# Selective state-space layer followed by gated feed-forward blocks, eight token tiles

A Trainium2 kernel in raw Bass, and a series of changes to it. Each change is traced through the code, then its result is given.

The kernel walks eight tiles of 512 tokens, two per sequence, in unrolled bodies from -1 to 8; body `i` scans tile `i` while it prepares tile `i + 1` and finishes tile `i - 1`. Each body has 64 slots, one per scan unit, and `PLAN` lays the dense matmuls over these slots in three PSUM banks of `ring`. PE spreads the time steps into `p_dt`, ScalarE turns them into decays, VectorE runs `tensor_tensor_scan` into `h_s`, and Pool and VectorE share the drive products in `bt_s`. SP loads tokens, weights, drive rows and the copies of `xb_s` that form `b_s`. All ordering between engines is by counting semaphores, with DMA increments of 16 and compute increments of 1.

## The inputs

The reference program's inputs, by name, type and shape:

~~~text
L0_attn_hidden_states: float32 [4, 1024, 256]
L0_attn_in_proj_w: float32 [768, 256]
L0_attn_dt_proj_w: float32 [256, 128]
L0_attn_dt_proj_b: float32 [256]
L0_attn_A_log: float32 [256, 32]
L0_attn_D_param: float32 [256]
L0_attn_out_proj_w: float32 [256, 256]
L0_attn_gate_w: float32 [704, 256]
L0_attn_up_w: float32 [704, 256]
L0_attn_down_w: float32 [256, 704]
L0_attn_norm1_w: float32 [256]
L0_attn_norm2_w: float32 [256]
L0_ffn_W1: float32 [1024, 256]
L0_ffn_W2: float32 [256, 1024]
L0_ffn_W3: float32 [1024, 256]
~~~

## The kernel

This version passes the check below. Parts that the changes do not touch are left out, as marked.

~~~python
from contextlib import ExitStack
import concourse.bass as bass
from concourse import mybir
F32 = mybir.dt.float32
F32R = mybir.dt.float32r
ALU = mybir.AluOpType
ACT = mybir.ActivationFunctionType
P = 128
D = 256
KD = D // P
SEQ = 1024
T = 512
SUB = T // P
TILES = 4 * SEQ // T
NS = 32
GH = 4
UH = 32
U = 2 * UH
FF = 704
GB = 5
H = 1024
HB = H // P
EPS = 1e-5
LAST = TILES - 1
PAIRS = U // 2
POOL_PAIRS = [0, 3, 5, 8, 11, 13, 16, 19, 21, 24, 27, 29]
DVE_PAIRS = [k for k in range(PAIRS) if k not in POOL_PAIRS]
RUN = 4
AHEAD = 3
LEAD = 3
B_SLOT = 30
def made(pairs, k):
    return sum(p <= k for p in pairs)
DT_BANK = [u % 3 for u in range(U - 1)] + [1]
DT_GAP = [4, 2] + [3] * (U - 3) + [2]
def unit_channel(u):
    j = u % UH
    return 8 * (j % 4) + j // 4
PRE = {"uT", "dtr", "xb", "dtp0", "dtp1", "c0"}
MID = {"z", "c1"}
PLAN = [
    ("c1", 0, 2, 0, 0), ("uT", 0, 4, 1, 2), ("uT", 1, 4, 2, 2), ("xb", 0, 2, 2, 2), ("out", 0, 4, 3, 4),
    ("out", 1, 4, 4, 5), ("z", 0, 2, 6, 8), ("z", 1, 2, 7, 9), ("dtr", 0, 2, 10, 10), ("hT", 0, 4, 11, 11),
    ("hT", 1, 4, 11, 11), ("gate", 0, 2, 12, 12), ("gate", 1, 2, 12, 12), ("up", 0, 2, 13, 15),
    ("gate", 2, 2, 15, 15), ("up", 1, 2, 15, 16), ("gate", 3, 2, 15, 19), ("up", 2, 2, 17, 19),
# ... lines 46 to 49 left out
    ("w1", 4, 2, 45, 45), ("w1", 5, 2, 45, 47), ("w3", 4, 2, 48, 48), ("w1", 6, 2, 49, 50), ("w3", 5, 2, 51, 51),
    ("w3", 6, 2, 51, 51), ("w1", 7, 2, 52, 52), ("dtp1", 0, 1, 53, 54), ("w3", 7, 2, 53, 53),
    ("w2", 0, 16, 55, 57), ("w2", 1, 16, 60, 61)
]
RING = 3
X_SLOT = 59
XL_SLOT = 57
XO_SLOT = 27
START_X_SLOT = 38
W2_SLOT = 15
KEPT_SLOT = 8
DT_STEP = 1
YG = 35
Y1 = 2
def place_steps():
    slots, ends = {}, {}
    for q, (stage, k, n, first, last) in enumerate(PLAN):
        for j in range(n):
            s = first + j * (last - first + 1) // n
            slots.setdefault(s, []).append((q, j))
            ends[stage, k] = s
    return slots, ends
STEPS, ENDS = place_steps()
BANK = {step[:2]: q % RING for q, step in enumerate(PLAN)}
def build(nc, x, in_w, dt_w, dt_b, a_log, d_par, out_w, gu_w, down_w, n1, n2, w1, w3, w2, ident, pick, ysel, had, out):
    with ExitStack() as ctx:
        def sb(name, shape, dt=F32):
            return ctx.enter_context(nc.sbuf_tensor(name, shape, dt))
        def bank(name):
            return ctx.enter_context(nc.psum_tensor(name, [P, T], F32))
        def sem(name):
            return ctx.enter_context(nc.semaphore(name))
# ... lines 82 to 116 left out
        had_s = th_s[:, 0, 0:P]
        hd_s = sb("hd_s", [P, HB, T])
        bn = sb("bn", [P, 3, SUB, 6])
        mv = sb("mv", [P, 2, SUB, 2])
        ve = sb("ve", [P, 3, 8])
        rs = sb("rs", [P, 3, 8])
        nm = sb("nm", [P, 2, 8])
        mb = sb("mb", [P, 2, 8])
        sq = sb("sq", [P, SUB])
        p_dt = [bank(f"p_dt{k}") for k in range(3)]
        p_b = bank("p_b")
        p_y = bank("p_y")
        ring = [bank(f"p_r{k}") for k in range(RING)]
        l_w = {w: sem(f"lw_{w}") for w in ("an", "par", "in", "ident", "dtw", "pick", "ysel", "had", "out", "gu", "down",
                                          "w13")}
        l_x, l_xo, l_out = sem("l_x"), sem("l_xo"), sem("l_out")
        l_xrep = [sem(f"l_xrep{h}") for h in range(2)]
        l_rows = sem("l_rows")
        l_dx = [sem(f"l_dx{k}") for k in range(4)]
        l_k = [sem(f"l_k{h}") for h in range(2)]
        l_b = [sem(f"l_b{h}") for h in range(2)]
        w_an, w_zero, w_pick, w_had, w_w2, w_w2c = (
            sem(f"w_{n}") for n in ("an", "zero", "pick", "had", "w2", "w2c"))
        pe_dt, pe_y = sem("pe_dt"), sem("pe_y")
        mm = {s: sem(f"mm_{s}") for s in ("uT", "dtr", "xb", "dtp", "z", "c0", "c1", "out", "hT", "gate", "up", "down",
                                         "xT",
                                         "w1", "w3", "w2")}
        a_dA, a_u, a_uT, a_xl, a_dtr, a_xb = (sem(f"a_{n}") for n in ("dA", "u", "uT", "xl", "dtr", "xb"))
        a_c = [sem(f"a_c{h}") for h in range(2)]
        a_b = [sem(f"a_b{h}") for h in range(2)]
        a_sp, a_dt, a_dth, a_zt = (sem(f"a_{n}") for n in ("sp", "dt", "dth", "zt"))
        a_sq, a_hn, a_hT, a_gt, a_xn, a_xT, a_ft = (sem(f"a_{n}") for n in
                                                          ("sq", "hn", "hT", "gt", "xn", "xT", "ft"))
        a_ve, a_kept, a_ms, a_ve2 = (sem(f"a_{n}") for n in ("ve", "kept", "ms", "ve2"))
        v_bt, v_sc, v_st, v_mv, v_zs, v_dtl = (sem(f"v_{n}") for n in ("bt", "sc", "st", "mv", "zs", "dtl"))
        v_yf, v_yz, v_h, v_ga, v_mh, v_x1, v_st2, v_mv2 = (
            sem(f"v_{n}") for n in ("yf", "yz", "h", "ga", "mh", "x1", "st2", "mv2"))
        v_fa, v_hd, v_o = sem("v_fa"), sem("v_hd"), sem("v_o")
        g_rr, g_rr2, g_car, g_bt, a_car = (sem(n) for n in ("g_rr", "g_rr2", "g_car", "g_bt", "a_car"))
        g_hc, g_r, g_r2, g_r3, g_dx, g_hx = (sem(f"g_{n}") for n in ("hc", "r", "r2", "r3", "dx", "hx"))
        dx_rows = nc.dram_tensor("dx_rows", [2, 2, P, T], F32).ap()
        x_t = x.rearrange("b s d -> (b s) d")
        out_t = out.rearrange("b s d -> (b s) d")
        def rows(dram, t):
            return dram[bass.ds(t * T, T), :].rearrange("(s p) d -> p s d", p=P)
        def bodies(eng, body):
            body(-1, 1, True, False, False)
            body(0, 0, True, True, False)
            body(1, 1, True, True, True)
            for pair in range(1, LAST // 2):
                body(pair * 2, 0, True, True, True)
                body(pair * 2 + 1, 1, True, True, True)
            body(LAST - 1, 0, True, True, True)
            body(LAST, 1, False, True, True)
            body(LAST + 1, 0, False, False, True)
        def known(i):
            return isinstance(i, int)
        def x_slot(i):
            return START_X_SLOT if known(i) and i == -1 else X_SLOT
        def from_tile(i, least):
            return not known(i) or i >= least
        block = ctx.enter_context(nc.Block())
        @block.sync
        def _(sp):
            sp.dma_start(tok[:, :, :], rows(x_t, 0)).then_inc(l_x, 16)
            sp.dma_start(ident_s[:, :], ident).then_inc(l_w["ident"], 16)
            sp.dma_start(in_s[:, :, :, :], in_w).then_inc(l_w["in"], 16)
# ... lines 184 to 188 left out
            def number(v):
                return v if known(v) else sp.to_reg(v)
            def load_run(t, par, r):
                p = unit_channel(4 * r)
                slot = 4 * (r % 4)
                h = r // 8
                kept_rows, scanned = number((t * 2 + h + 1) * 16), number(t * U + 4 * r - 12)
                if r % 8 == 0:
                    sp.wait_ge(l_rows, kept_rows)
                if known(t) and t == 0 and r == 0:
                    sp.wait_ge(w_pick, 1)
                if r >= 4 or from_tile(t, 1):
                    sp.wait_ge(v_sc, scanned)
                for g in range(GH):
                    src = dx_rows[par, h].rearrange("(a b g) t -> g b a t", a=4, g=GH)[g, p]
                    sp.dma_start(bt_s[NS * g:NS * g + NS, slot:slot + 4, :], src.partition_broadcast(NS))\
                      .then_inc(l_dx[r % 4], 16)
            def keep_rows(t, par, h):
                sp.wait_ge(g_dx, t * 2 + h + 1)
                sp.dma_start(dx_rows[par, h], dx_s[:, :]).then_inc(l_rows, 16)
            def load_dt(t, h):
                made_dt, spread_dt = number(t * 2 + h + 1), number((t - 1) * U + UH * (h + 1))
                sp.wait_ge(a_dth, made_dt)
                sp.wait_ge(v_dtl, made_dt)
                if from_tile(t, 1):
                    sp.wait_ge(pe_dt, spread_dt)
                for part in range(2):
                    for q in range(2):
                        sp.dma_start(kdt[64 * part:64 * part + 64, h, q, :].bitcast(F32),
                                     st_dt[64 * q:64 * q + 64, part, :].bitcast(F32)).then_inc(l_k[h], 16)
            def load_b(t, h):
                if from_tile(t, 1):
                    by_dve = number((t - 1) * len(DVE_PAIRS) + made(DVE_PAIRS, 16 * h + 15))
                    by_pool = number((t - 1) * len(POOL_PAIRS) + made(POOL_PAIRS, 16 * h + 15))
                    tiles = number(t)
                    sp.wait_ge(v_bt, by_dve)
                    if POOL_PAIRS:
                        sp.wait_ge(g_bt, by_pool)
                    sp.wait_ge(a_b[h], tiles)
                for g in range(GH):
                    sp.dma_start(b_s[NS * g:NS * g + NS, h, :], xb_s[64 + NS * h:96 + NS * h, :])\
                      .then_inc(l_b[h], 16)
            def load_xr(t, par, h):
                for g in range(GH):
                    sp.dma_start(xr_s[g:P:GH, par, h, :], xb_s[NS * h:NS * h + NS, :]).then_inc(l_xrep[h], 16)
            def start():
                sp.wait_ge(mm["uT"], 2)
                sp.dma_start(tok[:, :, :], rows(x_t, 1)).then_inc(l_x, 16)
                sp.wait_ge(a_xb, 1)
                load_xr(0, 0, 0)
                load_b(0, 0)
                keep_rows(0, 0, 0)
                load_run(0, 0, 0)
                load_dt(0, 0)
                load_run(0, 0, 1)
                load_xr(0, 0, 1)
                load_b(0, 1)
                load_run(0, 0, 2)
            def load_weights(i, u):
                if i == 0 and u == 44:
                    sp.dma_start(out_s[:, :, :], out_w).then_inc(l_w["out"], 16)
                if i == 0 and u in (48, 56):
                    k = (u - 48) // 8
                    sp.dma_start(gu_s[:, k, :, :], gu_w[:, k, :, :]).then_inc(l_w["gu"], 16)
                if i == 1 and u == 2:
                    sp.dma_start(down_s[:, 0:GB, :], down_w[:, 0:GB, :]).then_inc(l_w["down"], 16)
                    sp.dma_start(down_s[0:64, GB, :], down_w[0:64, GB, :]).then_inc(l_w["down"], 16)
                if i == 1 and u in (10, 18):
                    k = (u - 10) // 8
                    sp.dma_start(w1_s[:, k, :], w1[:, k, :]).then_inc(l_w["w13"], 16)
                    sp.dma_start(w3_s[:, k, :], w3[:, k, :]).then_inc(l_w["w13"], 16)
            def body(i, par, pre, units, post):
                nt = i + 1
                if known(i) and i == -1:
                    start()
                    return
                for u in range(U):
# ... lines 266 to 278 left out
                    if pre:
# ... lines 280 to 289 left out
                        if u == 40 and (not known(i) or nt < LAST):
                            if post:
                                sp.wait_ge(mm["xT"], i * 2)
                            sp.dma_start(tok[:, :, :], rows(x_t, nt + 1)).then_inc(l_x, 16)
                        if u == 63:
                            keep_rows(nt, 1 - par, 1)
# ... lines 296 to 300 left out
        def _(pe):
            freed = {"uT": (a_uT, 2), "dtr": (a_dtr, 1), "xb": (a_xb, 1), "dtp0": (v_dtl, 2), "dtp1": (v_dtl, 2),
# ... lines 303 to 305 left out
                     "w2": (v_o, 2)}
            def done(stage, k, tile):
                s, per = freed[stage]
                k = {"dtp1": 1}.get(stage, k)
                if (stage, k) == ("gate", GB):
                    s = v_mh
                pe.wait_ge(s, tile * per + k + 1)
            def tile_of(stage, i):
                return i + 1 if stage in PRE else i if stage in MID else i - 1
            def bank_free(q, i, on):
# ... lines 316 to 330 left out
            def spread(i, u):
                h, p = u // UH, unit_channel(u)
                n = i * U + u
                sel = pick_s[:, p % 16, :]
                if u % UH == 0:
                    pe.wait_ge(l_k[h], (i + 1) * 64)
                if u >= 3 or from_tile(i, 1):
                    pe.wait_ge(v_sc, n - DT_GAP[u] + 1)
                nc.tensor.matmul(p_dt[DT_BANK[u]][:, :], sel, kdt[:, h, p // 16, :], start=True, stop=True)\
                    .then_inc(pe_dt, 1)
            def sum_states(i, m):
                pe.wait_ge(g_hc, i * PAIRS + 2 * m + 2)
                if m % 8 == 0 and (m or from_tile(i, 1)):
                    pe.wait_ge(v_yz, i * 2 + m // 8)
                for j in range(4):
                    u = 4 * m + j
                    row = unit_channel(u) % 8
                    last = nc.tensor.matmul(p_y[32 * j:32 * j + 32, :], ysel_s[:, 28 - 4 * row:60 - 4 * row],
                                            h_s[:, u % 8, :], start=(m % 8 == 0), stop=(m % 8 == 7))
                last.then_inc(pe_y, 1)
            def dense(q, j, i, par, on):
                stage, k, n = PLAN[q][:3]
                t = tile_of(stage, i)
                ps = ring[q % RING]
                if j == 0:
                    bank_free(q, i, on)
                if stage in ("uT", "hT", "xT"):
                    src, ready = {"uT": (a_u, 1), "hT": (a_hn, 1), "xT": (a_xn, 1)}[stage]
                    if j == 0:
                        pe.wait_ge(src, t + 1)
                    ins = nc.tensor.transpose(ps[:, P * j:P * j + P], tok[:, j, P * k:P * k + P], ident_s[:, :])
                elif stage in ("dtr", "xb", "c0", "c1", "z"):
                    blk = {"dtr": 0, "xb": 1, "c0": 2, "c1": 3, "z": 4}[stage] + k
                    pe.wait_ge(a_uT, t * 2 + j + 1)
                    u_par = 1 - par if stage in PRE else par
                    ins = nc.tensor.matmul(ps[:, :], in_s[:, j, blk, :], uT_s[:, u_par, j, :],
                                           start=(j == 0), stop=(j == 1))
                elif stage in ("dtp0", "dtp1"):
                    pe.wait_ge(a_dtr, t + 1)
                    ins = nc.tensor.matmul(ps[:, :], dtw_s[:, int(stage[3]), :], dtr_s[:, :], start=True, stop=True)
                elif stage == "out":
                    s, c = 2 * k + j // 2, j % 2
                    if j == 0:
                        pe.wait_ge(v_yz, t * 2 + 2)
                    ins = nc.tensor.matmul(ps[:, D * (j // 2):D * (j // 2) + D], zs_s[:, c, P * s:P * s + P],
                                           out_s[:, c, :], start=(c == 0), stop=(c == 1))
                elif stage in ("gate", "up"):
                    blk = 2 * k + (stage == "up")
                    pe.wait_ge(a_hT, t * 2 + j + 1)
                    ins = nc.tensor.matmul(ps[:, :], gu_s[:, j, blk, :], nT[:, j, :], start=(j == 0), stop=(j == 1))
                elif stage == "down":
                    s, f = 2 * k + j // 6, j % 6
                    if k == 0:
                        pe.wait_ge(v_mh, t * 6 + f + 1)
                    n_in = 64 if f == GB else P
                    ins = nc.tensor.matmul(ps[:, D * (j // 6):D * (j // 6) + D], hd_s[0:n_in, f, P * s:P * s + P],
                                           down_s[0:n_in, f, :], start=(f == 0), stop=(f == GB))
                elif stage in ("w1", "w3"):
                    pe.wait_ge(a_xT, t * 2 + j + 1)
                    ins = nc.tensor.matmul(ps[:, :], (w1_s if stage == "w1" else w3_s)[:, j, P * k:P * k + P],
                                           nT[:, j, :], start=(j == 0), stop=(j == 1))
                else:
                    s, f = 2 * k + j // 8, j % 8
                    if k == 0:
                        pe.wait_ge(v_hd, t * 8 + f + 1)
                    ins = nc.tensor.matmul(ps[:, D * (j // 8):D * (j // 8) + D], hd_s[:, f, P * s:P * s + P],
                                           w2_s[:, f, :], start=(f == 0), stop=(f == HB - 1))
                if j == n - 1:
                    ins.then_inc(mm[stage[:3] if stage[:3] == "dtp" else stage], 1)
            def transform_w2(k):
                if k == 0:
                    pe.wait_ge(w_had, 6)
                    for stage, n, t in (("uT", 1, 1), ("xb", 0, 1), ("dtr", 0, 1), ("z", 1, 0), ("c1", 0, 0)):
                        done(stage, n, t)
                if k >= RING:
                    pe.wait_ge(w_w2c, k - RING + 1)
                nc.tensor.matmul(ring[k % RING][:, :], had_s, hd_s[:, 4 + k, :], start=True, stop=True)\
                    .then_inc(w_w2, 1)
            def weights_there(i, u):
                if i == 0 and u in range(W2_SLOT, W2_SLOT + 8, 2):
                    transform_w2((u - W2_SLOT) // 2)
                if i == 0 and u == W2_SLOT + 9:
                    pe.wait_ge(w_w2c, 4)
                if i == 1 and u == 0:
                    pe.wait_ge(l_w["out"], 16)
                if i == 1 and u == ENDS["hT", 1]:
                    pe.wait_ge(l_w["gu"], 32)
                if i == 1 and u == ENDS["gate", GB]:
                    pe.wait_ge(l_w["down"], 32)
                if i == 1 and u == ENDS["xT", 0]:
                    pe.wait_ge(l_w["w13"], 64)
            def body(i, par, pre, units, post):
                def on(stage):
                    return pre if stage in PRE else units if stage in MID else post
                for u in range(U):
                    if known(i):
                        weights_there(i, u)
                    if known(i) and i == -1 and u == ENDS["xb", 0]:
                        pe.wait_ge(l_w["in"], 16)
                    if known(i) and i == -1 and u == ENDS["dtp0", 0]:
                        pe.wait_ge(l_w["dtw"], 16)
                    if known(i) and i == -1 and u == U - 2:
                        pe.wait_ge(w_pick, 1)
                        pe.wait_ge(l_w["ysel"], 16)
                    if (units if u + 2 < U else pre):
                        spread(i + (u + 2) // U, (u + 2) % U)
                    if u == 2 and post:
                        sum_states(i - 1, 15)
                    if units and u >= 6 and (u - 6) % 4 == 0:
                        sum_states(i, (u - 6) // 4)
                    for q, j in STEPS.get(u, []):
                        if on(PLAN[q][0]):
                            dense(q, j, i, par, on)
            pe.wait_ge(l_w["ident"], 16)
            bodies(pe, body)
        @block.scalar
        def _(act):
            A = nc.scalar.activation
            act.dma_start(an_s[:, :], a_log).then_inc(l_w["an"], 16)
            act.dma_start(par_s[:, 0:2], n1).then_inc(l_w["par"], 16)
            act.dma_start(par_s[:, 4:6], dt_b).then_inc(l_w["par"], 16)
            act.dma_start(par_s[:, 2:4], n2).then_inc(l_w["par"], 16)
            act.dma_start(par_s[:, 6:8], d_par).then_inc(l_w["par"], 16)
            act.wait_ge(l_w["an"], 16)
            A(an_s[:, :], an_s[:, :], ACT.Exp).then_inc(w_an, 1)
            act.wait_ge(w_an, 1)
            A(an_s[:, :], an_s[:, :], ACT.Copy, scale=-1.0).then_inc(w_an, 1)
            act.wait_ge(w_an, 2)
            act.wait_ge(l_w["par"], 64)
            def keep_w2(k):
                act.wait_ge(w_w2, k + 1)
                src = ring[k % RING][:, :].rearrange("p (b d) -> p b d", d=D)
                A(w2_s[:, 2 * k:2 * k + 2, :], src, ACT.Copy).then_inc(w_w2c, 1)
            def keep_carry(k):
                act.wait_ge(v_sc, 2 * k + 2)
                two = slice(2 * k % 8, 2 * k % 8 + 2)
                A(carry[:, 2 * k:2 * k + 2], h_s[:, two, T - 1], ACT.Copy).then_inc(a_car, 1)
            def decay(i, u):
                act.wait_ge(pe_dt, i * U + u + 1)
                c = UH * (u // UH) + unit_channel(u)
                A(p_dt[DT_BANK[u]][:, :], p_dt[DT_BANK[u]][:, :], ACT.Exp, scale=an_s[:, c:c + 1]).then_inc(a_dA, 1)
            def x_spread(t):
                act.wait_ge(v_mv, t * 4 + 4)
                if from_tile(t, 1):
                    act.wait_ge(g_r, t)
                A(ve[:, 0, 0:SUB], mv[:, 0, :, 1], ACT.Copy, bias=EPS)
                A(ve[:, 0, SUB:], mv[:, 0, :, 1], ACT.Copy, scale=1.0 + EPS, bias=EPS * EPS)
                A(nm[:, 0, 0:SUB], mv[:, 0, :, 0], ACT.Copy, scale=-1.0)
                A(nm[:, 0, SUB:], mv[:, 0, :, 0], ACT.Copy, scale=-1.0).then_inc(a_ve, 1)
            def normalise(dst, src, scale, bias, signal):
                for s in range(SUB):
                    if bias is None:
                        ins = A(dst[:, s, :], src[:, s, :], ACT.Copy, scale=scale[:, s:s + 1])
                    else:
                        ins = A(dst[:, s, :], src[:, s, :], ACT.Identity, scale=scale[:, s:s + 1],
                                bias=bias[:, s:s + 1])
                ins.then_inc(signal, 1)
            def softplus(t, h):
                v = ring[BANK[f"dtp{h}", 0]][:, :]
                act.wait_ge(mm["dtp"], t * 2 + h + 1)
                A(v, v, ACT.Softplus, bias=par_s[:, 4 + h:5 + h]).then_inc(a_sp, 1)
            def keep_dt(t, h):
                m = t * 2 + h
                v = ring[BANK[f"dtp{h}", 0]][:, :]
                act.wait_ge(a_sp, m + 1)
                if h or from_tile(t, 1):
                    act.wait_ge(g_dx, m)
                A(dt_s[:, :], v, ACT.Copy).then_inc(a_dt, 1)
                if h:
                    act.wait_ge(l_k[0], (t + 1) * 64)
                elif from_tile(t, 1):
                    act.wait_ge(l_k[1], t * 64)
                A(st_dt[:, 0, :], v, ACT.Copy).then_inc(a_dth, 1)
            def body(i, par, pre, units, post):
                nt, pt, other = i + 1, i - 1, 1 - par
                for u in range(U):
# ... lines 507 to 514 left out
                    if units:
                        for k in range(2):
                            if u == ENDS["z", k] + 1:
                                act.wait_ge(mm["z"], i * 2 + k + 1)
                                if from_tile(i, 1):
                                    act.wait_ge(mm["out"], i * 2)
                                A(zs_s[:, k, :], ring[BANK["z", k]][:, :], ACT.Tanh, scale=0.5).then_inc(a_zt, 1)
                        if u == ENDS["c1", 0] + 1:
                            act.wait_ge(mm["c1"], i + 1)
                            if from_tile(i, 1):
                                act.wait_ge(g_hc, i * PAIRS)
                            A(c_s[:, 1, :], ring[BANK["c1", 0]][:, :], ACT.Copy).then_inc(a_c[1], 1)
                        if u == B_SLOT:
                            act.wait_ge(l_b[1], (i + 1) * 64)
                            act.wait_ge(v_bt, i * len(DVE_PAIRS) + made(DVE_PAIRS, 15))
                            A(p_b[:, :], b_s[:, 1, :], ACT.Copy).then_inc(a_b[1], 1)
                    if pre:
                        if u == x_slot(i) + 3 and (not known(i) or nt < LAST):
                            x_spread(nt + 1)
                        if u == KEPT_SLOT:
                            act.wait_ge(g_r, nt + 1)
                            if post:
                                act.wait_ge(a_xl, i)
                            A(kept[:, other, 0, :], rs[:, 0, 0:SUB], ACT.Copy)
                            A(kept[:, other, 1, :], mb[:, 0, 0:SUB], ACT.Copy).then_inc(a_kept, 1)
                        if u == B_SLOT + UH:
                            act.wait_ge(l_b[0], (nt + 1) * 64)
                            if units:
                                act.wait_ge(v_bt, nt * len(DVE_PAIRS))
                            A(p_b[:, :], b_s[:, 0, :], ACT.Copy).then_inc(a_b[0], 1)
                            if known(i) and i == -1:
                                A(sq[:, 0:1], one_s[:, 0:1], ACT.Exp)
                        if u == 0:
                            act.wait_ge(g_r, nt + 1)
                            normalise(tok, tok, rs[:, 0, SUB:], mb[:, 0, SUB:], a_u)
                        for k in range(2):
                            if u == ENDS["uT", k] + 1:
                                act.wait_ge(mm["uT"], nt * 2 + k + 1)
                                if from_tile(i, 1):
                                    act.wait_ge(mm["z"], i * 2)
                                A(uT_s[:, other, k, :], ring[BANK["uT", k]][:, :], ACT.Copy,
                                  scale=par_s[:, k:k + 1]).then_inc(a_uT, 1)
                        if u == ENDS["c0", 0] + 1:
                            act.wait_ge(mm["c0"], nt + 1)
                            if units:
                                act.wait_ge(g_hc, i * PAIRS + PAIRS // 2)
                            A(c_s[:, 0, :], ring[BANK["c0", 0]][:, :], ACT.Copy).then_inc(a_c[0], 1)
                        if u == ENDS["dtr", 0] + 1:
                            act.wait_ge(mm["dtr"], nt + 1)
                            if from_tile(nt, 1):
                                act.wait_ge(mm["dtp"], nt * 2)
                            A(dtr_s[:, :], ring[BANK["dtr", 0]][:, :], ACT.Copy).then_inc(a_dtr, 1)
                        if u == ENDS["xb", 0] + 1:
                            act.wait_ge(mm["xb"], nt + 1)
                            if from_tile(nt, 1):
                                for h in range(2):
                                    act.wait_ge(l_xrep[h], nt * 64)
                                act.wait_ge(l_b[0], nt * 64)
                                act.wait_ge(l_b[1], nt * 64)
                            A(xb_s[:, :], ring[BANK["xb", 0]][:, :], ACT.Copy).then_inc(a_xb, 1)
                        for h in range(2):
                            if u == ENDS[f"dtp{h}", 0] + 1:
# ... lines 577 to 595 left out
                    if post:
                        if u == ENDS["out", 1] + 2:
                            act.wait_ge(a_sq, pt * 2 + 2)
                            if from_tile(pt, 1):
                                act.wait_ge(g_r2, pt)
                            A(ve[:, 1, 0:SUB], sq[:, :], ACT.Copy, scale=1.0 / D, bias=EPS).then_inc(a_ms, 1)
                        if u == ENDS["down", 1] + 2:
                            act.wait_ge(v_mv2, pt * 4 + 4)
                            if from_tile(pt, 1):
                                act.wait_ge(g_r3, pt)
                            A(ve[:, 2, 0:SUB], mv[:, 1, :, 1], ACT.Copy, bias=EPS)
                            A(nm[:, 1, 0:SUB], mv[:, 1, :, 0], ACT.Copy, scale=-1.0).then_inc(a_ve2, 1)
                        if u == ENDS["out", 1] + 4:
                            act.wait_ge(g_r2, pt + 1)
                            if pre:
                                act.wait_ge(mm["uT"], nt * 2 + 2)
                            normalise(tok, res[:, other], rs[:, 1, :], None, a_hn)
                        for k in range(2):
                            if u == ENDS["hT", k] + 1:
# ... lines 615 to 617 left out
                                A(nT[:, k, :], ring[BANK["hT", k]][:, :], ACT.Copy,
                                  scale=par_s[:, 2 + k:3 + k]).then_inc(a_hT, 1)
                            if u == ENDS["xT", k] + 1:
                                act.wait_ge(mm["xT"], pt * 2 + k + 1)
                                act.wait_ge(mm["gate"], (pt + 1) * (GB + 1))
                                act.wait_ge(mm["up"], (pt + 1) * GB)
                                A(nT[:, k, :], ring[BANK["xT", k]][:, :], ACT.Copy).then_inc(a_xT, 1)
                        for f in range(GB + 1):
                            if u == ENDS["gate", f] + 1:
# ... lines 627 to 652 left out
        def _(dve):
            V = nc.vector
# ... lines 655 to 657 left out
            def keep_pick():
                dve.wait_ge(l_w["pick"], 16)
                V.tensor_copy(pick_s[:, :, :].rearrange("p a b -> p (a b)"),
                              bt_s[:, 0:4, :].rearrange("p a b -> p (a b)")).then_inc(w_pick, 1)
            def butterflies():
                dve.wait_ge(l_w["had"], 32)
                for n, d in enumerate((4, 2, 1)):
                    if n:
                        dve.wait_ge(w_had, 2 * n)
                    a, b = (0, 4) if n % 2 == 0 else (4, 0)
                    src, dst = (hd_s[:, o:o + 4, :].rearrange("p a (b c) -> p (a b c)", c=D)
                                .rearrange("p (o two e) -> p o two e", two=2, e=d * D) for o in (a, b))
                    V.tensor_tensor(dst[:, :, 0, :], src[:, :, 0, :], src[:, :, 1, :], ALU.add).then_inc(w_had, 1)
                    V.tensor_tensor(dst[:, :, 1, :], src[:, :, 0, :], src[:, :, 1, :], ALU.subtract)\
                        .then_inc(w_had, 1)
            def drive(i, k):
                h, r = k // 16, k // 2
                two = slice(2 * k % 16, 2 * k % 16 + 2)
                if k == [p for p in DVE_PAIRS if p // 16 == h][0]:
                    dve.wait_ge(a_b[h], i + 1)
                dve.wait_ge(l_dx[r % 4], (i * 4 + r // 4 + 1) * 64)
                V.tensor_tensor(bt_s[:, two, :], bt_s[:, two, :],
                                p_b[:, :].unsqueeze(1).broadcast_to([P, 2, T]), ALU.mult).then_inc(v_bt, 1)
            def scan(i, par, u):
                n, k = i * U + u, u // 2
                dve.wait_ge(a_dA, n + 1)
                if u % 2 == 0:
                    if k in POOL_PAIRS:
                        dve.wait_ge(g_bt, i * len(POOL_PAIRS) + made(POOL_PAIRS, k))
                    else:
                        dve.wait_ge(v_bt, i * len(DVE_PAIRS) + made(DVE_PAIRS, k))
                    if par and known(i) and i == 1:
                        dve.wait_ge(a_car, k + 1)
# ... lines 691 to 694 left out
                V.tensor_tensor_scan(h_s[:, u % 8, :], p_dt[DT_BANK[u]][:, :], bt_s[:, u % 16, :],
                                     carry[:, u:u + 1] if par else 0.0, ALU.mult, ALU.add).then_inc(v_sc, 1)
            def gate_y(t, par, h):
                m = t * 2 + h
                dve.wait_ge(pe_y, t * (U // 4) + 8 * h + 8)
                V.scalar_tensor_tensor(out=p_y[:, :], in0=xr_s[:, par, h, :], scalar=par_s[:, 6 + h:7 + h],
                                       in1=p_y[:, :], op0=ALU.mult, op1=ALU.add).then_inc(v_yf, 1)
            def gate_z(t, par, h):
                dve.wait_ge(v_yf, t * 2 + h + 1)
                dve.wait_ge(v_zs, t * 2 + h + 1)
                V.scalar_tensor_tensor(out=zs_s[:, h, :], in0=zs_s[:, h, :], scalar=0.5, in1=p_y[:, :], op0=ALU.mult,
                                       op1=ALU.mult).then_inc(v_yz, 1)
            def low_dt(t, h):
                m = t * 2 + h
                if h:
                    dve.wait_ge(l_k[0], (t + 1) * 64)
                elif from_tile(t, 1):
                    dve.wait_ge(l_k[1], t * 64)
                dve.wait_ge(a_dth, m + 1)
                V.tensor_tensor(st_dt[:, 1, :], ring[BANK[f"dtp{h}", 0]][:, :], st_dt[:, 0, :].bitcast(F32),
                                ALU.subtract).then_inc(v_dtl, 1)
            def x_stats(t, s):
                if s == 0:
                    dve.wait_ge(l_x, (t + 1) * 16)
                if from_tile(t, 1):
                    dve.wait_ge(a_ve, t)
                for k in (s, s + 1):
                    V.bn_stats(bn[:, 0, k, :], tok[:, k, :]).then_inc(v_st, 1)
            def x_moments(t):
                dve.wait_ge(v_st, t * 4 + 4)
                V.tensor_copy(nm[:, 1, 4:5], half_s[:, 0:1])
                for s in range(SUB):
                    V.bn_aggr(mv[:, 0, s, :], bn[:, 0, s, :]).then_inc(v_mv, 1)
            def body(i, par, pre, units, post):
                nt, pt, other = i + 1, i - 1, 1 - par
                for u in range(U):
                    if known(i) and i == -1 and u == ENDS["dtr", 0]:
                        butterflies()
                    if known(i) and i == -1 and u == ENDS["dtp0", 0] + 5:
                        keep_pick()
                        dve.wait_ge(l_w["par"], 64)
                    if known(i) and i == 0 and u == 1:
                        low_dt(0, 1)
                    if pre and (not known(i) or nt < LAST):
                        if u in (x_slot(i), x_slot(i) + 1):
                            x_stats(nt + 1, 2 * (u - x_slot(i)))
                        if u == x_slot(i) + 2:
                            x_moments(nt + 1)
                    if u % 2 == 0 and (units if u + 2 < U else pre) and (u // 2 + 1) % PAIRS in DVE_PAIRS:
                        drive(i + (u + 2) // U, (u // 2 + 1) % PAIRS)
                    if units:
                        scan(i, par, u)
                    if post and u == Y1:
# ... lines 748 to 767 left out
                            def view(stage):
                                return ring[BANK[stage, k]][:, :].rearrange("p (s d) -> p s d", d=D)
# ... lines 770 to 831 left out
        def _(pool):
            G = nc.gpsimd
            pool.wait_ge(w_zero, 2)
            def x_norm(t):
                pool.wait_ge(a_ve, t + 1)
                if from_tile(t, 1):
                    pool.wait_ge(a_kept, t)
                    pool.wait_ge(a_u, t)
                G.tensor_tensor(rs[:, 0, :], ve[:, 0, :], half_s[:, :], ALU.pow).then_inc(g_rr, 1)
                pool.wait_ge(g_rr, t + 1)
                G.tensor_tensor(mb[:, 0, :], nm[:, 0, :], rs[:, 0, :], ALU.mult).then_inc(g_r, 1)
            def drive_rows(t, par, h):
                m = t * 2 + h
                pool.wait_ge(a_dt, m + 1)
                pool.wait_ge(l_xrep[h], (t + 1) * 64)
                if h or from_tile(t, 1):
                    pool.wait_ge(l_rows, m * 16)
                G.tensor_tensor(dx_s[:, :], dt_s[:, :], xr_s[:, par, h, :], ALU.mult).then_inc(g_dx, 1)
            def drive(i, k):
                h, r = k // 16, k // 2
                two = slice(2 * k % 16, 2 * k % 16 + 2)
                if k == [p for p in POOL_PAIRS if p // 16 == h][0]:
                    pool.wait_ge(l_b[h], (i + 1) * 64)
                pool.wait_ge(l_dx[r % 4], (i * 4 + r // 4 + 1) * 64)
                G.tensor_tensor(bt_s[:, two, :], bt_s[:, two, :],
                                b_s[:, h, :].unsqueeze(1).broadcast_to([P, 2, T]), ALU.mult).then_inc(g_bt, 1)
            def body(i, par, pre, units, post):
                nt, pt, other = i + 1, i - 1, 1 - par
                for u in range(U):
# ... lines 861 to 872 left out
                            pool.wait_ge(a_car, k + 1)
                        elif par == 0:
                            G.tensor_tensor(carry[:, u - 1:u + 1], h_s[:, two, T - 1], one_s[:, :], ALU.mult)\
                                .then_inc(g_car, 1)
                            pool.wait_ge(g_car, (i - 2) * (PAIRS // 2) + k + 1)
                        G.tensor_tensor(h_s[:, two, :], h_s[:, two, :],
                                        c_s[:, h, :].unsqueeze(1).broadcast_to([P, 2, T]), ALU.mult)\
                            .then_inc(g_hc, 1)
                    if pre:
                        if u == x_slot(i) + 3 and (not known(i) or nt < LAST):
                            x_norm(nt + 1)
                        for h in range(2):
                            if u == ENDS[f"dtp{h}", 0] + 4 and not (known(i) and i == -1 and h):
                                drive_rows(nt, other, h)
                    if post:
                        if u == ENDS["out", 1] + 2:
                            pool.wait_ge(a_ms, pt + 1)
                            if from_tile(pt, 1):
                                pool.wait_ge(a_hn, pt)
# ... lines 892 to 914 left out
def kernel(**inputs):
# ... lines 916 to 918 left out
    def arr(name):
        return np.asarray(inputs["L0_" + name])
    def blocks(w, cols):
        return w.reshape(-1, P, cols).transpose(1, 0, 2)
# ... lines 923 to 955 left out
    for name, a in data.items():
        arrays[f"in_{name}"] = np.ascontiguousarray(a)
        args[name] = nc.dram_tensor(f"in_{name}", a.shape, F32, kind="ExternalInput").ap()
    args["out"] = nc.dram_tensor("out_0", (4, SEQ, D), F32, kind="ExternalOutput").ap()
# ... lines 960 to 963 left out
~~~

## The check

Each version is built for the chip and then run in the instruction-level simulator with its race detector on. The run must end, and the outputs must be finite and agree with the reference within bounds. A version can fail by a data race (a PSUM bank conflict among them), a semaphore race, a deadlock, NaN or inf, wrong values, a read of memory that it has not written, or a refusal by the build. The simulator fills memory that was never written with NaN and refuses most reads of bytes that still belong to an earlier tile.

## Change 1, to the kernel above

~~~diff
--- before.py
+++ after.py
@@ -237,20 +237,19 @@
                 sp.wait_ge(a_xb, 1)
                 load_xr(0, 0, 0)
                 load_b(0, 0)
+                load_b(0, 1)
                 keep_rows(0, 0, 0)
                 load_run(0, 0, 0)
                 load_dt(0, 0)
                 load_run(0, 0, 1)
                 load_xr(0, 0, 1)
-                load_b(0, 1)
                 load_run(0, 0, 2)
             def load_weights(i, u):
-                if i == 0 and u == 44:
+                if i == 0 and u == 48:
                     sp.dma_start(out_s[:, :, :], out_w).then_inc(l_w["out"], 16)
-                if i == 0 and u in (48, 56):
-                    k = (u - 48) // 8
-                    sp.dma_start(gu_s[:, k, :, :], gu_w[:, k, :, :]).then_inc(l_w["gu"], 16)
-                if i == 1 and u == 2:
+                if (i, u) in ((0, 60), (1, 1)):
+                    sp.dma_start(gu_s[:, i, :, :], gu_w[:, i, :, :]).then_inc(l_w["gu"], 16)
+                if i == 1 and u == 6:
                     sp.dma_start(down_s[:, 0:GB, :], down_w[:, 0:GB, :]).then_inc(l_w["down"], 16)
                     sp.dma_start(down_s[0:64, GB, :], down_w[0:64, GB, :]).then_inc(l_w["down"], 16)
                 if i == 1 and u in (10, 18):
~~~

The change moves `load_b(0, 1)` ahead of `keep_rows(0, 0, 0)` in `start` and shifts the issue slots of the `out_s`, `gu_s` and `down_s` loads. Two things are to be checked: whether `load_b(0, 1)` in its new place copies written rows of `xb_s` and signals `l_b[1]` once, and whether each moved load is issued once, into free bytes, with PE's `l_w` waits covering it.

`start` waits for `a_xb` at 1 before `load_xr(0, 0, 0)`, so ScalarE's copy into all 128 partitions of `xb_s` is complete. `load_b(0, 1)` reads rows 96 to 127 and, with `t` at 0, waits for nothing. Its four copies raise `l_b[1]` by 64. ScalarE's `p_b` copy at slot 30 of body 0 waits for 64, and so does its next write of `xb_s`. The call is moved, so the count is still 64 for tile 0.

The `out_s` load goes from slot 44 to 48 of body 0, the `gu_s` halves from 48 and 56 to (0, 60) and (1, 1), and the `down_s` pair from slot 2 to 6 of body 1. Each test matches once, and `i` gives `gu_s` index 0, then 1. All are later in SP's order, so whatever freed the bytes before still precedes them.

The readers are post stages, first on in body 1. PE waits for `out` at 16 in slot 0, `gu` at 32 in slot 11, behind (1, 1), and `down` at 32 at the start of the slot in which the last `gate` block ends; `gate` needs `hT`, which ends at slot 11. Every wait asks for the full count.

Verdict: it passes the check.

Result: the version passed the check.

## Change 2, to the kernel above

~~~diff
--- before.py
+++ after.py
@@ -23,7 +23,7 @@
 EPS = 1e-5
 LAST = TILES - 1
 PAIRS = U // 2
-POOL_PAIRS = [0, 3, 5, 8, 11, 13, 16, 19, 21, 24, 27, 29]
+POOL_PAIRS = [0, 3, 5, 9, 11, 13, 16, 19, 21, 24, 25, 27, 29]
 DVE_PAIRS = [k for k in range(PAIRS) if k not in POOL_PAIRS]
 RUN = 4
 AHEAD = 3
@@ -33,6 +33,11 @@
     return sum(p <= k for p in pairs)
 DT_BANK = [u % 3 for u in range(U - 1)] + [1]
 DT_GAP = [4, 2] + [3] * (U - 3) + [2]
+ROW_UNITS = range(3, U, 4)
+def by_row(i, u):
+    return i >= 1 and u in ROW_UNITS
+def spreads(i, u):
+    return u + 1 if i == 0 else U + (i - 1) * (U - len(ROW_UNITS)) + u + 1 - made(ROW_UNITS, u)
 def unit_channel(u):
     j = u % UH
     return 8 * (j % 4) + j // 4
~~~

The change gives Pool thirteen pairs instead of twelve, replacing 8 by 9 and adding 25, and defines `ROW_UNITS`, `by_row` and `spreads`. Two things are to be checked: whether every `v_bt` and `g_bt` wait counts the products by the new lists before `bt_s`, `b_s` or `p_b` is reused, and whether Pool's adjacent pairs 24 and 25 close no cycle of waits with `scan` and `load_run`.

Pool's list now has six pairs in half 0 and seven in half 1, which leaves VectorE ten and nine. Every count comes from `len` and `made`: `load_b` waits for `v_bt` at `(t - 1)` times 19 plus 10 or 19, and `g_bt` at `(t - 1)` times 13 plus 6 or 13. ScalarE rewrites `p_b` after 19`i` + 10 and after 19`nt`. The first pairs of the halves stay 0 and 16 on Pool, 1 and 17 on VectorE. `load_run` reuses `bt_s` after `v_sc`, and each pair's scan has waited for its product. The counts therefore match the new division.

Pairs 24 and 25 are units 48 to 51, all in run 12. Both `drive` calls wait for `l_dx[0]` at `(4i + 4) * 64`, and that run's load waits for `v_sc` at 64`i` + 36, scans 0 to 35. Pair 25 thus asks for nothing beyond what pair 24 awaited, and neither needs its own scan.

Pair 9 shares run 4 with pair 8, whose load waits only for `v_sc` at 64`i` + 4, scans 0 to 3. VectorE drives pair 8 at slot 14, behind those scans and ahead of `scan` 16. No wait points back.

Verdict: it passes the check.

Result: the version passed the check.

## Change 3, on top of change 1

~~~diff
--- before.py
+++ after.py
@@ -56,6 +56,7 @@
 XL_SLOT = 57
 XO_SLOT = 27
 START_X_SLOT = 38
+SUM_SLOT = 50
 W2_SLOT = 15
 KEPT_SLOT = 8
 DT_STEP = 1
@@ -123,6 +124,8 @@
         nm = sb("nm", [P, 2, 8])
         mb = sb("mb", [P, 2, 8])
         sq = sb("sq", [P, SUB])
+        xs = sb("xs", [P, 2, SUB])
+        pad = sb("pad", [P, D])
         p_dt = [bank(f"p_dt{k}") for k in range(3)]
         p_b = bank("p_b")
         p_y = bank("p_y")
@@ -148,6 +151,7 @@
         a_sq, a_hn, a_hT, a_gt, a_xn, a_xT, a_ft = (sem(f"a_{n}") for n in
                                                           ("sq", "hn", "hT", "gt", "xn", "xT", "ft"))
         a_ve, a_kept, a_ms, a_ve2 = (sem(f"a_{n}") for n in ("ve", "kept", "ms", "ve2"))
+        a_xs, a_xm, a_xq = (sem(f"a_{n}") for n in ("xs", "xm", "xq"))
         v_bt, v_sc, v_st, v_mv, v_zs, v_dtl = (sem(f"v_{n}") for n in ("bt", "sc", "st", "mv", "zs", "dtl"))
         v_yf, v_yz, v_h, v_ga, v_mh, v_x1, v_st2, v_mv2 = (
             sem(f"v_{n}") for n in ("yf", "yz", "h", "ga", "mh", "x1", "st2", "mv2"))
@@ -399,8 +403,9 @@
             def transform_w2(k):
                 if k == 0:
                     pe.wait_ge(w_had, 6)
-                    for stage, n, t in (("uT", 1, 1), ("xb", 0, 1), ("dtr", 0, 1), ("z", 1, 0), ("c1", 0, 0)):
-                        done(stage, n, t)
+                    for r in range(RING):
+                        stage, n = [p for p in PLAN[r::RING] if p[0] in PRE | MID and p[4] < W2_SLOT][-1][:2]
+                        done(stage, n, tile_of(stage, 0))
                 if k >= RING:
                     pe.wait_ge(w_w2c, k - RING + 1)
                 nc.tensor.matmul(ring[k % RING][:, :], had_s, hd_s[:, 4 + k, :], start=True, stop=True)\
@@ -455,7 +460,6 @@
             act.wait_ge(w_an, 1)
             A(an_s[:, :], an_s[:, :], ACT.Copy, scale=-1.0).then_inc(w_an, 1)
             act.wait_ge(w_an, 2)
-            act.wait_ge(l_w["par"], 64)
             def keep_w2(k):
                 act.wait_ge(w_w2, k + 1)
                 src = ring[k % RING][:, :].rearrange("p (b d) -> p b d", d=D)
@@ -468,6 +472,24 @@
                 act.wait_ge(pe_dt, i * U + u + 1)
                 c = UH * (u // UH) + unit_channel(u)
                 A(p_dt[DT_BANK[u]][:, :], p_dt[DT_BANK[u]][:, :], ACT.Exp, scale=an_s[:, c:c + 1]).then_inc(a_dA, 1)
+            def x_sum(t, s):
+                if s == 0:
+                    act.wait_ge(l_x, (t + 1) * 16)
+                A(pad[:, :], tok[:, s, :], ACT.Copy, accum_out=xs[:, 0, s:s + 1]).then_inc(a_xs, 1)
+            def x_mean(t):
+                act.wait_ge(a_xs, (t - 2) * SUB + SUB)
+                act.wait_ge(g_r, t)
+                A(nm[:, 0, 0:SUB], xs[:, 0, :], ACT.Copy, scale=-1.0 / D)
+                A(nm[:, 0, SUB:], xs[:, 0, :], ACT.Copy, scale=-1.0 / D).then_inc(a_xm, 1)
+            def x_square(t, s):
+                if s == 0:
+                    act.wait_ge(a_xm, t - 1)
+                A(pad[:, :], tok[:, s, :], ACT.Square, bias=nm[:, 0, s:s + 1], accum_out=xs[:, 1, s:s + 1])\
+                    .then_inc(a_xq, 1)
+            def x_variance(t):
+                act.wait_ge(a_xq, (t - 2) * SUB + SUB)
+                A(ve[:, 0, 0:SUB], xs[:, 1, :], ACT.Copy, scale=1.0 / D, bias=EPS)
+                A(ve[:, 0, SUB:], xs[:, 1, :], ACT.Copy, scale=(1.0 + EPS) / D, bias=EPS * EPS).then_inc(a_ve, 1)
             def x_spread(t):
                 act.wait_ge(v_mv, t * 4 + 4)
                 if from_tile(t, 1):
@@ -528,8 +550,17 @@
                             act.wait_ge(v_bt, i * len(DVE_PAIRS) + made(DVE_PAIRS, 15))
                             A(p_b[:, :], b_s[:, 1, :], ACT.Copy).then_inc(a_b[1], 1)
                     if pre:
-                        if u == x_slot(i) + 3 and (not known(i) or nt < LAST):
+                        if i == -1 and u == x_slot(i) + 3:
                             x_spread(nt + 1)
+                        if i >= 0 and nt < LAST:
+                            if u - SUM_SLOT in range(SUB):
+                                x_sum(nt + 1, u - SUM_SLOT)
+                            if u == SUM_SLOT + SUB:
+                                x_mean(nt + 1)
+                            if u - SUM_SLOT - SUB - 1 in range(SUB):
+                                x_square(nt + 1, u - SUM_SLOT - SUB - 1)
+                            if u == min(SUM_SLOT + 2 * SUB + 2, U - 1):
+                                x_variance(nt + 1)
                         if u == KEPT_SLOT:
                             act.wait_ge(g_r, nt + 1)
                             if post:
@@ -548,6 +579,8 @@
                             normalise(tok, tok, rs[:, 0, SUB:], mb[:, 0, SUB:], a_u)
                         for k in range(2):
                             if u == ENDS["uT", k] + 1:
+                                if i == -1:
+                                    act.wait_ge(l_w["par"], 64)
                                 act.wait_ge(mm["uT"], nt * 2 + k + 1)
                                 if from_tile(i, 1):
                                     act.wait_ge(mm["z"], i * 2)
@@ -734,7 +767,7 @@
                         dve.wait_ge(l_w["par"], 64)
                     if known(i) and i == 0 and u == 1:
                         low_dt(0, 1)
-                    if pre and (not known(i) or nt < LAST):
+                    if i == -1:
                         if u in (x_slot(i), x_slot(i) + 1):
                             x_stats(nt + 1, 2 * (u - x_slot(i)))
                         if u == x_slot(i) + 2:
@@ -878,7 +911,7 @@
                                         c_s[:, h, :].unsqueeze(1).broadcast_to([P, 2, T]), ALU.mult)\
                             .then_inc(g_hc, 1)
                     if pre:
-                        if u == x_slot(i) + 3 and (not known(i) or nt < LAST):
+                        if u == (x_slot(i) + 3 if i == -1 else min(SUM_SLOT + 2 * SUB + 3, U - 1)) and nt < LAST:
                             x_norm(nt + 1)
                         for h in range(2):
                             if u == ENDS[f"dtp{h}", 0] + 4 and not (known(i) and i == -1 and h):
~~~

The change computes later tiles' input mean and variance on ScalarE through `xs` and `pad`, derives the waits of `transform_w2` from `PLAN`, and delays ScalarE's `l_w["par"]` wait. Two things are to be checked: whether the `done` calls in `transform_w2` free all three `ring` banks, and whether successive writes of `pad` by `x_sum` and `x_square` are ordered as the race detector requires.

Body 0 has `post` false, so among the printed rows that end before slot 15 the last live users are `z` 0 in bank 0, `z` 1 in bank 1 and `dtr` in bank 2. The slices `PLAN[r::RING]` select these three, with tile 0 for `z` and tile 1 for `dtr`. Each bank's last user is named once.

In body 0 ScalarE issues `x_sum(2, 0)` at slot 50 and `x_sum(2, 1)` at slot 51. Both write all of `pad`. The first waits for `l_x`; the second, with `s` at 1, waits for nothing. The first write signals `a_xs`, whose first wait is in `x_mean` at slot 54, behind all four sums. The path through `decay` does not help: the matmul for unit n waits for the scan of unit n - 3, so it proves only a decay three units back, issued before slot 50.

The two writes of `pad` are therefore unordered for the detector, and the squares from slot 55 repeat the fault later. Neither order of the two writes would change a result: `pad` is only a destination, and the sums go to separate columns of `xs`.

Verdict: it fails with a data race.

Result: the version failed with a data race.

~~~text
RaceCondition: Single-core race (core 0)
WRITE(pad) without proper synchronization with prior op WRITE(pad) which is Activation instruction #134, but this WRITE is only synchronized with Activation instructions through #129.
Prior Instruction I-5516 : ACT Activation wait:S[l_x]>=48 out=[dt.float32@pad_set:[[256, 128], [1, 256]], dt.float32@xs_set:[[8, 128], [1, 1]]] in=[dt.float32@tok_set:[[1024, 128], [1, 256]], 0, 1, 0] func=ActivationFunctionType.Copy  update:S[a_xs]++1
Current Instruction I-5519 : ACT Activation out=[dt.float32@pad_set:[[256, 128], [1, 256]], dt.float32@xs_set+1:[[8, 128], [1, 1]]] in=[dt.float32@tok_set+256:[[1024, 128], [1, 256]], 0, 1, 0] func=ActivationFunctionType.Copy  update:S[a_xs]++1
~~~

## Change 4, on top of change 1

~~~diff
--- before.py
+++ after.py
@@ -56,6 +56,7 @@
 XL_SLOT = 57
 XO_SLOT = 27
 START_X_SLOT = 38
+SUM_SLOT = 50
 W2_SLOT = 15
 KEPT_SLOT = 8
 DT_STEP = 1
@@ -123,6 +124,8 @@
         nm = sb("nm", [P, 2, 8])
         mb = sb("mb", [P, 2, 8])
         sq = sb("sq", [P, SUB])
+        xs = sb("xs", [P, 2, SUB])
+        pad = sb("pad", [P, D])
         p_dt = [bank(f"p_dt{k}") for k in range(3)]
         p_b = bank("p_b")
         p_y = bank("p_y")
@@ -148,6 +151,7 @@
         a_sq, a_hn, a_hT, a_gt, a_xn, a_xT, a_ft = (sem(f"a_{n}") for n in
                                                           ("sq", "hn", "hT", "gt", "xn", "xT", "ft"))
         a_ve, a_kept, a_ms, a_ve2 = (sem(f"a_{n}") for n in ("ve", "kept", "ms", "ve2"))
+        a_xs, a_xm, a_xq = (sem(f"a_{n}") for n in ("xs", "xm", "xq"))
         v_bt, v_sc, v_st, v_mv, v_zs, v_dtl = (sem(f"v_{n}") for n in ("bt", "sc", "st", "mv", "zs", "dtl"))
         v_yf, v_yz, v_h, v_ga, v_mh, v_x1, v_st2, v_mv2 = (
             sem(f"v_{n}") for n in ("yf", "yz", "h", "ga", "mh", "x1", "st2", "mv2"))
@@ -399,8 +403,9 @@
             def transform_w2(k):
                 if k == 0:
                     pe.wait_ge(w_had, 6)
-                    for stage, n, t in (("uT", 1, 1), ("xb", 0, 1), ("dtr", 0, 1), ("z", 1, 0), ("c1", 0, 0)):
-                        done(stage, n, t)
+                    for r in range(RING):
+                        stage, n = [p for p in PLAN[r::RING] if p[0] in PRE | MID and p[4] < W2_SLOT][-1][:2]
+                        done(stage, n, tile_of(stage, 0))
                 if k >= RING:
                     pe.wait_ge(w_w2c, k - RING + 1)
                 nc.tensor.matmul(ring[k % RING][:, :], had_s, hd_s[:, 4 + k, :], start=True, stop=True)\
@@ -441,6 +446,7 @@
                         if on(PLAN[q][0]):
                             dense(q, j, i, par, on)
             pe.wait_ge(l_w["ident"], 16)
+            pe.wait_ge(l_w["in"], 16)
             bodies(pe, body)
         @block.scalar
         def _(act):
@@ -455,7 +461,6 @@
             act.wait_ge(w_an, 1)
             A(an_s[:, :], an_s[:, :], ACT.Copy, scale=-1.0).then_inc(w_an, 1)
             act.wait_ge(w_an, 2)
-            act.wait_ge(l_w["par"], 64)
             def keep_w2(k):
                 act.wait_ge(w_w2, k + 1)
                 src = ring[k % RING][:, :].rearrange("p (b d) -> p b d", d=D)
@@ -468,6 +473,30 @@
                 act.wait_ge(pe_dt, i * U + u + 1)
                 c = UH * (u // UH) + unit_channel(u)
                 A(p_dt[DT_BANK[u]][:, :], p_dt[DT_BANK[u]][:, :], ACT.Exp, scale=an_s[:, c:c + 1]).then_inc(a_dA, 1)
+            def x_sum(t, s):
+                if s == 0:
+                    act.wait_ge(l_x, (t + 1) * 16)
+                    if t > 2:
+                        act.wait_ge(a_xq, (t - 2) * SUB)
+                else:
+                    act.wait_ge(a_xs, (t - 2) * SUB + s)
+                A(pad[:, :], tok[:, s, :], ACT.Copy, accum_out=xs[:, 0, s:s + 1]).then_inc(a_xs, 1)
+            def x_mean(t):
+                act.wait_ge(a_xs, (t - 2) * SUB + SUB)
+                act.wait_ge(g_r, t)
+                A(nm[:, 0, 0:SUB], xs[:, 0, :], ACT.Copy, scale=-1.0 / D)
+                A(nm[:, 0, SUB:], xs[:, 0, :], ACT.Copy, scale=-1.0 / D).then_inc(a_xm, 1)
+            def x_square(t, s):
+                if s == 0:
+                    act.wait_ge(a_xm, t - 1)
+                else:
+                    act.wait_ge(a_xq, (t - 2) * SUB + s)
+                A(pad[:, :], tok[:, s, :], ACT.Square, bias=nm[:, 0, s:s + 1], accum_out=xs[:, 1, s:s + 1])\
+                    .then_inc(a_xq, 1)
+            def x_variance(t):
+                act.wait_ge(a_xq, (t - 2) * SUB + SUB)
+                A(ve[:, 0, 0:SUB], xs[:, 1, :], ACT.Copy, scale=1.0 / D, bias=EPS)
+                A(ve[:, 0, SUB:], xs[:, 1, :], ACT.Copy, scale=(1.0 + EPS) / D, bias=EPS * EPS).then_inc(a_ve, 1)
             def x_spread(t):
                 act.wait_ge(v_mv, t * 4 + 4)
                 if from_tile(t, 1):
@@ -528,8 +557,17 @@
                             act.wait_ge(v_bt, i * len(DVE_PAIRS) + made(DVE_PAIRS, 15))
                             A(p_b[:, :], b_s[:, 1, :], ACT.Copy).then_inc(a_b[1], 1)
                     if pre:
-                        if u == x_slot(i) + 3 and (not known(i) or nt < LAST):
+                        if i == -1 and u == x_slot(i) + 3:
                             x_spread(nt + 1)
+                        if i >= 0 and nt < LAST:
+                            if u - SUM_SLOT in range(SUB):
+                                x_sum(nt + 1, u - SUM_SLOT)
+                            if u == SUM_SLOT + SUB:
+                                x_mean(nt + 1)
+                            if u - SUM_SLOT - SUB - 1 in range(SUB):
+                                x_square(nt + 1, u - SUM_SLOT - SUB - 1)
+                            if u == min(SUM_SLOT + 2 * SUB + 2, U - 1):
+                                x_variance(nt + 1)
                         if u == KEPT_SLOT:
                             act.wait_ge(g_r, nt + 1)
                             if post:
@@ -548,6 +586,8 @@
                             normalise(tok, tok, rs[:, 0, SUB:], mb[:, 0, SUB:], a_u)
                         for k in range(2):
                             if u == ENDS["uT", k] + 1:
+                                if i == -1:
+                                    act.wait_ge(l_w["par"], 64)
                                 act.wait_ge(mm["uT"], nt * 2 + k + 1)
                                 if from_tile(i, 1):
                                     act.wait_ge(mm["z"], i * 2)
@@ -734,7 +774,7 @@
                         dve.wait_ge(l_w["par"], 64)
                     if known(i) and i == 0 and u == 1:
                         low_dt(0, 1)
-                    if pre and (not known(i) or nt < LAST):
+                    if i == -1:
                         if u in (x_slot(i), x_slot(i) + 1):
                             x_stats(nt + 1, 2 * (u - x_slot(i)))
                         if u == x_slot(i) + 2:
@@ -878,7 +918,7 @@
                                         c_s[:, h, :].unsqueeze(1).broadcast_to([P, 2, T]), ALU.mult)\
                             .then_inc(g_hc, 1)
                     if pre:
-                        if u == x_slot(i) + 3 and (not known(i) or nt < LAST):
+                        if u == (x_slot(i) + 3 if i == -1 else min(SUM_SLOT + 2 * SUB + 3, U - 1)) and nt < LAST:
                             x_norm(nt + 1)
                         for h in range(2):
                             if u == ENDS[f"dtp{h}", 0] + 4 and not (known(i) and i == -1 and h):
~~~

The change moves later tiles' input statistics to ScalarE with waits between `pad` writes, derives `transform_w2`'s waits from `PLAN`, adds an early `l_w["in"]` wait and delays `l_w["par"]`. Two things are to be checked: whether the `a_xs`, `a_xm` and `a_xq` counts order every reuse of `pad`, `xs` and `nm`, and whether `par_s` is loaded before ScalarE first reads it.

The new path serves `t` from 2 to 7. `x_sum(t, s)` with `s` above 0 waits for `a_xs` at `(t - 2) * 4 + s`, the previous write of `pad`. `x_mean` waits for all four sums and `x_square(t, 0)` for `a_xm` at `t - 1`, the mean of that tile; later squares wait for `a_xq` at `(t - 2) * 4 + s`. `x_sum(t, 0)` beyond tile 2 waits for `a_xq` at `(t - 2) * 4`, every earlier square, which also puts it behind the mean that read `xs[:, 0]`.

`x_mean(t)` waits for `g_r` at `t`: Pool has used `nm` and `ve` of tile `t - 1`, and Pool waited on `a_ve`, so `x_variance(t - 1)` has read `xs[:, 1]`. Each reuse of `pad`, `xs` and `nm` is ordered.

Four loads raise `l_w["par"]` to 64. In body -1 both `uT` stages end at slot 2, so the new wait stands at slot 3, ahead of the copy with `scale=par_s[:, k:k + 1]`. The `normalise` at slot 0 uses `rs` and `mb`, `decay` uses `an_s`, and `softplus` follows `dtr`, which ends at slot 10. `par_s` is loaded before its first use.

Verdict: it passes the check.

Result: the version passed the check.
